# A change to a kernel

A Trainium2 kernel in raw Bass. Each change is traced through the code before it is run; then its result is given, and at the end why.

## The inputs

From the reference program:

~~~python
kernel_name = 'mk_prb_d1_jaxref_r8_848171'
_drawn_inputs = setup_inputs
def setup_inputs(seed: int=0):
    np.random.seed(seed)
    _w = jnp.asarray
    def _L0_attn_setup():
        import jax, jax.numpy as jnp
        import numpy as np
        HIDDEN = 512
        HEAD_DIM = 128
        N_Q_HEADS = 32
        N_KV_HEADS = 8
        SLIDING_WINDOW = 128
        ROPE_THETA = 10000.0
        BATCH, SEQ = (1, 256)
        def _rope(t, pos):
            d = t.shape[-1]
            half = d // 2
            inv_freq = ROPE_THETA ** (-jnp.arange(half, dtype=jnp.float32) / half)
            ang = pos[:, None].astype(jnp.float32) * inv_freq[None, :]
            cos = jnp.cos(ang)[None, :, None, :]
            sin = jnp.sin(ang)[None, :, None, :]
            t1, t2 = (t[..., :half], t[..., half:])
            return jnp.concatenate([t1 * cos - t2 * sin, t1 * sin + t2 * cos], axis=-1)
        key = jax.random.key(seed)
        ks = jax.random.split(key, 5)
        w_scale = HIDDEN ** (-0.5)
        return {'x': jax.random.normal(ks[0], (BATCH, SEQ, HIDDEN), jnp.float32), 'wq': jax.random.normal(ks[1], (HIDDEN, N_Q_HEADS * HEAD_DIM), jnp.float32) * w_scale, 'wk': jax.random.normal(ks[2], (HIDDEN, N_KV_HEADS * HEAD_DIM), jnp.float32) * w_scale, 'wv': jax.random.normal(ks[3], (HIDDEN, N_KV_HEADS * HEAD_DIM), jnp.float32) * w_scale, 'wo': jax.random.normal(ks[4], (N_Q_HEADS * HEAD_DIM, HIDDEN), jnp.float32) * w_scale}
    _L0_attn_in = _L0_attn_setup()
    def _L0_ffn_setup():
        import jax, jax.numpy as jnp
        import numpy as np
        H, FF = (512, 1792)
        B, S = (4, 256)
        key = jax.random.key(seed)
        ks = jax.random.split(key, 7)
        x = jax.random.normal(ks[0], (B, S, H), dtype=jnp.float32)
        gate_t = jax.random.randint(ks[1], (FF, H), -1, 2, dtype=jnp.int32)
        up_t = jax.random.randint(ks[2], (FF, H), -1, 2, dtype=jnp.int32)
        down_t = jax.random.randint(ks[3], (H, FF), -1, 2, dtype=jnp.int32)
        gate_s = jax.random.uniform(ks[4], (FF,), jnp.float32, 0.01, 0.1)
        up_s = jax.random.uniform(ks[5], (FF,), jnp.float32, 0.01, 0.1)
        down_s = jax.random.uniform(ks[6], (H,), jnp.float32, 0.01, 0.1)
        return {'x': x, 'gate_t': gate_t, 'up_t': up_t, 'down_t': down_t, 'gate_s': gate_s, 'up_s': up_s, 'down_s': down_s}
    _L0_ffn_in = _L0_ffn_setup()
    _d = {'L0_attn_x': _L0_attn_in['x'], 'L0_attn_wq': _L0_attn_in['wq'], 'L0_attn_wk': _L0_attn_in['wk'], 'L0_attn_wv': _L0_attn_in['wv'], 'L0_attn_wo': _L0_attn_in['wo'], 'L0_ffn_gate_t': _L0_ffn_in['gate_t'], 'L0_ffn_up_t': _L0_ffn_in['up_t'], 'L0_ffn_down_t': _L0_ffn_in['down_t'], 'L0_ffn_gate_s': _L0_ffn_in['gate_s'], 'L0_ffn_up_s': _L0_ffn_in['up_s'], 'L0_ffn_down_s': _L0_ffn_in['down_s']}
    _x0 = _d['L0_attn_x']
    _d['L0_attn_x'] = jax.random.normal(jax.random.fold_in(jax.random.key(seed), 1), (8, 256, 512), dtype=_x0.dtype)
    del _x0
    return _d
def setup_inputs(seed=0):
    import zlib
    import numpy as np
    out = dict(_drawn_inputs(seed))
    spreads = {}
    factors = {}
    for name, (base, spread) in spreads.items():
        noise = np.random.default_rng([zlib.crc32(name.encode()), seed]).standard_normal(out[name].shape)
        drawn = base * np.exp(spread * noise) if base else spread * noise
        out[name] = jnp.asarray(drawn.astype(out[name].dtype))
    for name, factor in factors.items():
        out[name] = (out[name] * factor).astype(out[name].dtype)
    return out
~~~

## The kernel

This version passes the check below. Parts that the changes do not touch are left out, as marked.

~~~python
from contextlib import ExitStack
import concourse.bass as bass
import numpy as np
from concourse import mybir
F32 = mybir.dt.float32
F32R = mybir.dt.float32r
I32 = mybir.dt.int32
BF16 = mybir.dt.bfloat16
ACT = mybir.ActivationFunctionType
ALU = mybir.AluOpType
AX = mybir.AxisListType
P = 128
BATCH, SEQ, HID = 8, 256, 512
TOKENS = BATCH * SEQ
FF = 1792
Q_HEADS, KV_HEADS, DH = 32, 8, 128
HALF = DH // 2
WINDOW = 128
THETA = 10000.0
EPS = 1e-5
SM_SCALE = DH ** -0.5
MASKED = -3.0e38
BIGGEST = 3.4e38
KB = HID // P
CHUNK = 512
CHUNKS = TOKENS // CHUNK
TB = CHUNK // P
G = Q_HEADS // KV_HEADS
FBLOCKS = FF // P
PAIRS = FBLOCKS // 2
TILES = TOKENS // P
K_TILE, Q_TILE, V_TILE, O_TILE = 0, 1, 1 + G, 2 + G
IN_TILES, W_TILES = 2 + G, 2 + 2 * G
RAW = 5
F_TILES = 6
def rope_tables():
    inv_freq = np.float32(THETA) ** (-np.arange(HALF, dtype=np.float32) / np.float32(HALF))
    angle = np.arange(SEQ, dtype=np.float32)[None, :] * inv_freq.astype(np.float32)[:, None]
    cos, sin = np.cos(angle), np.sin(angle)
    return np.concatenate([np.concatenate([cos, cos]), np.concatenate([-sin, sin])], axis=1).astype(np.float32)
# ... lines 41 to 48 left out
def block_kernel(nc, x, wq, wk, wv, wo, gate, up, down, gate_s, up_s, down_s, rope, masks, sides, ident, out):
    with ExitStack() as ctx:
        def sem(name):
            return ctx.enter_context(nc.semaphore(name))
        def tensors(stack, **shapes):
            return [stack.enter_context(nc.sbuf_tensor(n, s, d)) for n, (s, d) in shapes.items()]
        xt_hi, xt_lo, acc, rope_sb, mask_sb, side_sb, ident_sb = tensors(
            ctx, xt_hi=([P, KB, TOKENS], F32R), xt_lo=([P, KB, TOKENS], F32R),
            acc=([P, TILES, HID], F32), rope_sb=([P, 2, SEQ], F32), mask_sb=([P, 3 * P], F32),
            side_sb=([P, 2, P], F32), ident_sb=([P, P], F32))
        with ExitStack() as ff:
            (gu_hi, d_hi, d_lo, magnitudes, gu_lo, h_hi, h_lo, gs_sb, us_sb, ds_sb, fraw, stats, moments, var_eps,
             power, rstd, peaks, flags, xn, gated, h32) = tensors(
                ff, gu_hi=([P, 4, 512], F32R), d_hi=([P, 2, 512], F32R), d_lo=([P, 2, 512], F32R),
                magnitudes=([P, 4, 512], BF16), gu_lo=([P, 4, 512], F32R),
                h_hi=([P, 2, TOKENS], F32R), h_lo=([P, 2, TOKENS], F32R),
                gs_sb=([P, FBLOCKS], F32), us_sb=([P, FBLOCKS], F32), ds_sb=([P, HID], F32),
                fraw=([P, F_TILES, 512], I32),
                stats=([P, TILES, 6], F32),
                moments=([P, TILES, 2], F32), var_eps=([P, TILES], F32), power=([P, TB], F32),
                rstd=([P, TILES], F32), peaks=([P, 2], F32), flags=([P, 2], F32),
                xn=([P, 2, TB, HID], F32), gated=([P, 2, CHUNK], F32),
                h32=([P, 2, CHUNK], F32))
        (aw_hi, aw_lo, q_sb, k_sb, swap, vt_sb, v_hi, v_lo, s_late, s_early, pt_hi, pt_lo, at_hi, at_lo,
         negmax, sums, rsums, araw) = tensors(
            ctx, aw_hi=([P, W_TILES, 512], F32R), aw_lo=([P, W_TILES, 512], F32R),
            q_sb=([P, G, CHUNK], F32), k_sb=([P, 2, CHUNK], F32), swap=([P, 2, CHUNK], F32),
            vt_sb=([P, CHUNK], F32), v_hi=([P, TB, DH], F32R), v_lo=([P, TB, DH], F32R),
            s_late=([P, 2, G, 2 * P], F32), s_early=([P, 2, G, P], F32),
            pt_hi=([P, 3, G * P], F32R), pt_lo=([P, 3, G * P], F32R),
            at_hi=([P, 2, G * P], F32R), at_lo=([P, 2, G * P], F32R),
            negmax=([P, 2, 2 * G], F32), sums=([P, 2, 2 * G], F32), rsums=([P, 2, 2 * G], F32),
            araw=([P, RAW, 512], F32))
        scaled = xn[:].rearrange("p a t h -> p (a t) h")
        SCALED = 2 * TB
        bank = [ctx.enter_context(nc.psum_tensor(f"bank{i}", [P, 512], F32)) for i in range(8)]
        x_loaded = [[sem(f"x_loaded{c}_{t}") for t in range(TB)] for c in range(CHUNKS)]
        ident_loaded, scales_loaded, tables_loaded = sem("ident_loaded"), sem("scales_loaded"), sem("tables_loaded")
        stats_done, moments_done, eps_added = sem("stats_done"), sem("moments_done"), sem("eps_added")
        power_set, rstd_done, xn_done = sem("power_set"), sem("rstd_done"), sem("xn_done")
        xt_ready, xt_hi_done, xt_lo_done = sem("xt_ready"), sem("xt_hi_done"), sem("xt_lo_done")
        fraw_loaded = [sem(f"fraw_loaded{i}") for i in range(F_TILES)]
# ... lines 91 to 93 left out
        h_hi_done, h_lo_done = sem("h_hi_done"), sem("h_lo_done")
        down_ready, down_scaled, ff_added = sem("down_ready"), sem("down_scaled"), sem("ff_added")
        araw_loaded = [sem(f"araw_loaded{i}") for i in range(RAW)]
        aw_hi_done, aw_lo_done = sem("aw_hi_done"), sem("aw_lo_done")
        proj_ready, swapped, cos_done, sin_done, qk_done = (
            sem("proj_ready"), sem("swapped"), sem("cos_done"), sem("sin_done"), sem("qk_done"))
        vt_done, v_ready, v_hi_done, v_done = sem("vt_done"), sem("v_ready"), sem("v_hi_done"), sem("v_done")
        scores_ready, scores_used, exp_done = sem("scores_ready"), sem("scores_used"), sem("exp_done")
        rsums_done, probs_done = sem("rsums_done"), sem("probs_done")
        late_merged, pt_ready, pt_hi_done, pt_done = (
            sem("late_merged"), sem("pt_ready"), sem("pt_hi_done"), sem("pt_done"))
        hi_parted, lo_parted = sem("hi_parted"), sem("lo_parted")
        at_ready, at_hi_done, at_done = sem("at_ready"), sem("at_hi_done"), sem("at_done")
        wo_ready, wo_added, stored = sem("wo_ready"), sem("wo_added"), sem("stored")
        def in_pass(r, per_pass, item, before=0):
            return r * per_pass + (item + 1 + before)
        def in_step(g, c, per_step, item, before=0):
            return g * (CHUNKS * per_step) + (c * per_step + item + 1 + before)
        def puts_off(g, c):
            return isinstance(g, int) and (g, c) == (KV_HEADS - 1, CHUNKS - 2)
        def held(engine, count):
            return count if isinstance(count, int) else engine.to_reg(count)
        def tokens(c):
            return slice(c * CHUNK, (c + 1) * CHUNK)
        def f32(ap):
            return ap.bitcast(F32)
        def parted(pt):
            return [pt[:, i, :].rearrange("p (h i) -> p h i", h=G) for i in (1, 2)]
        def side(late):
            return side_sb[:, late:late + 1, :].broadcast_to([P, G, P])
        def weight_block(w, tile, kb):
            return w[:, tile, kb * P:(kb + 1) * P]
        def fw_hi(tile):
            return gu_hi[:, tile, :] if tile < 4 else d_hi[:, tile - 4, :]
        def fw_lo(tile):
            return gu_lo[:, tile, :] if tile < 4 else d_lo[:, tile - 4, :]
        GU = 2 * CHUNKS
        GATE_UP, DOWN = 0, 1
        PT_BANK = (5, 6)
        AT_BANK = 7
        block = ctx.enter_context(nc.Block())
        @block.sync
        def _(sp):
            x_v = x.rearrange("(c t p) h -> c p t h", c=CHUNKS, p=P)
            out_v = out.rearrange("(c t p) h -> c p t h", c=CHUNKS, p=P)
            def load_x(c):
                for t in range(TB):
                    sp.dma_start(acc[:, c * TB + t, :], x_v[c][:, t, :]).then_inc(x_loaded[c][t], 16)
            def load_ff(r, tile):
                src = (gate, up, gate, up, down, down)[tile]
                f = r * 2 + (0, 0, 1, 1, 0, 1)[tile]
                sp.dma_start(fraw[:, tile, :], src[f]).then_inc(fraw_loaded[tile], 16)
            load_x(0)
            sp.dma_start(ident_sb[:], ident).then_inc(ident_loaded, 16)
            for tile in (0, 1):
                load_ff(0, tile)
            load_x(1)
            for dst, src in ((gs_sb, gate_s), (us_sb, up_s)):
                sp.dma_start(dst[:], src).then_inc(scales_loaded, 16)
            sp.dma_start(ds_sb[:], down_s.partition_broadcast(P)).then_inc(scales_loaded, 16)
            load_x(2)
            for tile in (2, 3):
# ... lines 156 to 162 left out
            with sp.Fori(0, PAIRS - 1) as r:
                for tile in range(F_TILES):
                    sp.wait_ge(fw_lo_done, in_pass(r, F_TILES, tile))
                    load_ff(r + 1, tile)
            def load_attention(g, tile):
                slot = tile % RAW
                if tile == K_TILE:
                    src = wk[g]
                elif tile < V_TILE:
                    src = wq[g * G + (tile - Q_TILE)]
                elif tile == V_TILE:
                    src = wv[g]
                else:
                    src = wo[g * G + (tile - O_TILE)]
                sp.dma_start(araw[:, slot, :], src).then_inc(araw_loaded[slot], 16)
            sp.wait_ge(h_lo_done, GU * (PAIRS + 1))
            for tile in range(RAW):
                load_attention(0, tile)
            for tile in range(RAW, W_TILES):
                sp.wait_ge(aw_lo_done, tile - RAW + 1)
                load_attention(0, tile)
            with sp.Fori(0, KV_HEADS - 1) as g:
                for tile in range(W_TILES):
                    sp.wait_ge(aw_lo_done, g * W_TILES + (W_TILES + tile - RAW + 1))
                    load_attention(g + 1, tile)
            for c in range(CHUNKS):
                for t in range(TB):
                    sp.wait_ge(wo_added, in_step(KV_HEADS - 1, c, TB, t, TB))
                    sp.dma_start(out_v[c][:, t, :], acc[:, c * TB + t, :]).then_inc(stored, 16)
            sp.wait_ge(stored, 16 * TILES)
        @block.tensor
        def _(pe):
            def product(dst, w_hi, w_lo, x_hi, x_lo, first, last, w_lo_too=True, x_lo_too=True):
                passes = [(w_hi, x_hi)] + [(w_hi, x_lo)] * x_lo_too + [(w_lo, x_hi)] * w_lo_too
                for n, (w, v) in enumerate(passes):
                    mm = nc.tensor.matmul(dst, w, v, start=first and n == 0,
                                          stop=last and n == len(passes) - 1)
                return mm
            def transpose_rows(c):
                pe.wait_ge(xn_done, TB * (c + 1))
                for kb in range(KB):
                    n = c * KB + kb
# ... lines 205 to 247 left out
            def ff_pass(r, blocks):
                by_flag(r, GATE_UP, lambda with_lo: gates_and_ups(r, blocks, with_lo))
                by_flag(r, DOWN, lambda with_lo: downs(r, with_lo))
# ... lines 251 to 261 left out
            def project(g, c, j):
                if c == 0:
                    pe.wait_ge(aw_lo_done, g * W_TILES + (j + 1))
                if j >= 2:
                    pe.wait_ge(cos_done, in_step(g, c, 1 + G, j - 2))
# ... lines 267 to 269 left out
                last.then_inc(proj_ready, 1)
            def project_next(g, c, j):
                if j < 2:
                    pe.wait_ge(wo_added, in_step(g, c - 1, TB, 2 + j, TB))
                if c + 1 < CHUNKS:
                    project(g, c + 1, j)
                else:
                    project(g + 1, 0, j)
            def transpose_v():
                for t in range(TB):
                    last = nc.tensor.transpose(bank[AT_BANK][:, t * DH:(t + 1) * DH],
                                               vt_sb[:, t * P:(t + 1) * P], ident_sb[:])
                last.then_inc(v_ready, 1)
            def scores(g, c, b):
                if b == 0:
                    pe.wait_ge(qk_done, in_step(g, c, 1 + G, G))
                early, late = b * SEQ, b * SEQ + P
                keys = k_sb[:, c % 2, b * SEQ:(b + 1) * SEQ]
                for pair in range(G // 2):
                    pe.wait_ge(scores_used, in_step(g, c, 6, 3 * b + pair - 3, 6))
                    for h in (2 * pair, 2 * pair + 1):
                        last = nc.tensor.matmul(bank[2 + pair][:, (h % 2) * SEQ:(h % 2 + 1) * SEQ],
                                                q_sb[:, h, late:late + P], keys, start=True, stop=True)
                    last.then_inc(scores_ready, 1)
                pe.wait_ge(scores_used, in_step(g, c, 6, 3 * b - 1, 6))
                for h in range(G):
                    last = nc.tensor.matmul(bank[4][:, h * P:(h + 1) * P], q_sb[:, h, early:early + P],
                                            keys[:, 0:P], start=True, stop=True)
                last.then_inc(scores_ready, 1)
            def transpose_probs(g, c, b, late):
                n = 2 * b + late
                pe.wait_ge(probs_done, in_step(g, c, 4, n))
                pe.wait_ge(pt_done, in_step(g, c, 4, n - 2, 4))
                for h in range(G):
                    src = s_late[:, b, h, 0:P] if late else s_early[:, b, h, :]
                    last = nc.tensor.transpose(bank[PT_BANK[late]][:, h * P:(h + 1) * P], src, ident_sb[:])
                last.then_inc(pt_ready, 1)
# ... lines 307 to 322 left out
            def output(g, c, b, late, has_next):
                n = 2 * b + late
                pe.wait_ge(at_done, in_step(g, c, 4, n))
                if n == 0 and c == 0:
                    pe.wait_ge(aw_lo_done, g * W_TILES + W_TILES)
                if n >= 2:
                    pe.wait_ge(wo_added, in_step(g, c, TB, n - 2, TB))
                elif not has_next:
                    pe.wait_ge(wo_added, in_step(g, c - 1, TB, n + 2, TB))
                elif n == 0:
                    pe.wait_ge(cos_done, in_step(g, c + 1, 1 + G, G))
                else:
                    pe.wait_ge(vt_done, in_step(g, c + 1, 1, 0))
                for h in range(G):
                    last = product(bank[n % 2][:], at_hi[:, late, h * P:(h + 1) * P],
                                   at_lo[:, late, h * P:(h + 1) * P], aw_hi[:, O_TILE + h, :],
                                   aw_lo[:, O_TILE + h, :], h == 0, h == G - 1)
                last.then_inc(wo_ready, 1)
            def step(g, c, has_next):
                ng, nxt = (g, c + 1) if c + 1 < CHUNKS else (g + 1, 0)
                if has_next:
                    project_next(g, c, K_TILE)
                scores(g, c, 1)
                if has_next:
                    for h in range(G - 1):
                        project_next(g, c, Q_TILE + h)
                else:
                    output(g, c - 1, 1, 0, True)
                transpose_probs(g, c, 0, 0)
                transpose_probs(g, c, 0, 1)
                if not has_next:
                    output(g, c - 1, 1, 1, True)
# ... lines 355 to 368 left out
                if has_next:
                    scores(ng, nxt, 0)
                    pe.wait_ge(vt_done, in_step(g, c + 1, 1, 0))
                    pe.wait_ge(at_done, in_step(g, c, 4, 3))
                    transpose_v()
# ... lines 374 to 387 left out
        def _(act):
# ... lines 389 to 405 left out
            def ff_pass(r, has_next, with_rows=False):
                for n in range(GU):
                    if with_rows and n + 1 < CHUNKS:
                        xt_high(n + 1)
                    slot_read = held(act, in_pass(r, GU, n - 2, GU))
                    ready = held(act, in_pass(r, GU, n))
                    act.wait_ge(scales_loaded, 48)
                    act.wait_ge(gate_ready, ready)
                    act.wait_ge(h32_done, slot_read)
                    f = n // CHUNKS
                    nc.scalar.activation(gated[:, n % 2, :], bank[n % 2][:], ACT.Silu,
                                         scale=gs_sb[:, bass.ds(r * 2 + f, 1)]).then_inc(silu_done, 1)
                    if n > 0:
                        h_high(r, n - 1)
                    if with_rows and n == CHUNKS - 2:
                        find_peak(0, GATE_UP)
                    if n == CHUNKS + 1:
                        find_peak(r, DOWN)
                    if with_rows and n == 0:
                        for tile in (2, 3):
                            split_ff(0, tile)
                    if n == (1 if with_rows else 0):
                        for tile in (4, 5):
                            split_ff(r, tile)
                    if n == CHUNKS and has_next:
                        act.wait_ge(up_ready, in_pass(r, GU, n - 1))
                        for tile in (0, 1):
                            split_ff(r + 1, tile)
                h_high(r, GU - 1)
                if has_next:
                    act.wait_ge(up_ready, in_pass(r, GU, GU - 1))
                    for tile in (2, 3):
                        split_ff(r + 1, tile)
                    find_peak(r + 1, GATE_UP)
            for tile in (0, 1):
                split_ff(0, tile)
            xt_high(0)
            ff_pass(0, True, with_rows=True)
            with act.Fori(1, PAIRS - 1) as r:
                ff_pass(r, True)
            ff_pass(PAIRS - 1, False)
            def swap_halves(g, c, j):
                n = (1 + G) * c + j
                act.wait_ge(proj_ready, in_step(g, c, IN_TILES, j))
                if not (isinstance(g, int) and g == 0 and n < 2):
                    act.wait_ge(qk_done, in_step(g, c, 1 + G, j - 2))
                nc.scalar.activation(swap[0:HALF, n % 2, :], bank[j % 2][HALF:P, :], ACT.Copy)
                nc.scalar.activation(swap[HALF:P, n % 2, :], bank[j % 2][0:HALF, :],
                                     ACT.Copy).then_inc(swapped, 1)
            def copy_vt(g, c):
                act.wait_ge(proj_ready, in_step(g, c, IN_TILES, V_TILE))
                nc.scalar.activation(vt_sb[:], bank[V_TILE % 2][:], ACT.Copy).then_inc(vt_done, 1)
            def v_high(g, c):
                act.wait_ge(v_ready, in_step(g, c, 1, 0))
                nc.scalar.activation(v_hi[:].rearrange("p t d -> p (t d)"), bank[AT_BANK][:],
                                     ACT.Copy).then_inc(v_hi_done, 1)
            def exponentials(g, c, b, which):
                act.wait_ge(scores_used, in_step(g, c, 6, 3 * b + which, 6))
                heads = (0, 1, 2, 3) if which == 2 else (2 * which, 2 * which + 1)
                for h in heads:
                    s = s_early[:, b, h, :] if which == 2 else s_late[:, b, h, :]
                    col = h + (G if which == 2 else 0)
                    last = nc.scalar.activation(s, s, ACT.Exp, scale=-1.0, bias=negmax[:, b, col:col + 1],
                                                accum_out=sums[:, b, col:col + 1])
                last.then_inc(exp_done, 1)
            def pt_high(g, c, b, late):
                n = 2 * b + late
                act.wait_ge(pt_ready, in_step(g, c, 4, n))
                if b == 1:
                    act.wait_ge(at_ready, in_step(g, c, 4, late))
                nc.scalar.activation(pt_hi[:, late, :], bank[PT_BANK[late]][:],
                                     ACT.Copy).then_inc(pt_hi_done, 1)
            def at_high(g, c, b, late):
                n = 2 * b + late
                act.wait_ge(at_ready, in_step(g, c, 4, n))
                if b == 1:
                    act.wait_ge(wo_ready, in_step(g, c, TB, late))
                nc.scalar.activation(at_hi[:, late, :], bank[AT_BANK][:], ACT.Copy).then_inc(at_hi_done, 1)
            def step(g, c, has_next):
                ng, nxt = (g, c + 1) if c + 1 < CHUNKS else (g + 1, 0)
                for which in range(3):
                    exponentials(g, c, 0, which)
                if has_next:
                    swap_halves(ng, nxt, K_TILE)
                exponentials(g, c, 1, 0)
                exponentials(g, c, 1, 1)
                if has_next:
                    swap_halves(ng, nxt, Q_TILE)
                exponentials(g, c, 1, 2)
                if has_next:
                    swap_halves(ng, nxt, Q_TILE + 1)
                    swap_halves(ng, nxt, Q_TILE + 2)
                pt_high(g, c, 0, 0)
                pt_high(g, c, 0, 1)
                if has_next:
                    swap_halves(ng, nxt, Q_TILE + 3)
                at_high(g, c, 0, 0)
                if has_next:
                    copy_vt(ng, nxt)
                pt_high(g, c, 1, 0)
                at_high(g, c, 0, 1)
                pt_high(g, c, 1, 1)
                at_high(g, c, 1, 0)
                at_high(g, c, 1, 1)
                if has_next:
                    v_high(ng, nxt)
            for j in range(1 + G):
                swap_halves(0, 0, j)
            copy_vt(0, 0)
            v_high(0, 0)
            with act.Fori(0, KV_HEADS - 1) as g:
                for c in range(CHUNKS):
                    step(g, c, True)
            for c in range(CHUNKS):
                step(KV_HEADS - 1, c, c < CHUNKS - 1)
        @block.vector
        def _(dve):
# ... lines 523 to 538 left out
            def normalise(c):
                dve.wait_ge(rstd_done, c + 1)
                if c >= 2:
                    dve.wait_ge(xt_ready, KB * (c - 1))
                for t in range(TB):
                    tile = c * TB + t
                    nc.vector.tensor_scalar(xn[:, c % 2, t, :], acc[:, tile, :], moments[:, tile, 0:1],
                                            rstd[:, tile:tile + 1], ALU.subtract,
                                            ALU.mult).then_inc(xn_done, 1)
            def xt_low(c):
                for kb in range(KB):
                    dve.wait_ge(xt_hi_done, c * KB + kb + 1)
                    nc.vector.tensor_tensor(xt_lo[:, kb, tokens(c)], bank[4 + kb][:],
                                            f32(xt_hi[:, kb, tokens(c)]),
                                            ALU.subtract).then_inc(xt_lo_done, 1)
            def hidden(r, n):
                dve.wait_ge(silu_done, in_pass(r, GU, n, GU))
# ... lines 556 to 561 left out
            def split_ff(r, tile):
                dve.wait_ge(fw_hi_done, in_pass(r, F_TILES, tile))
                nc.vector.tensor_tensor(fw_lo(tile), fraw[:, tile, :], f32(fw_hi(tile)),
                                        ALU.subtract).then_inc(fw_lo_done, 1)
            def split_attention(g, tile):
                slot = tile % RAW
                dve.wait_ge(araw_loaded[slot], g * (16 * (W_TILES // RAW)) + (tile // RAW + 1) * 16)
                nc.vector.tensor_copy(aw_hi[:, tile, :], araw[:, slot, :]).then_inc(aw_hi_done, 1)
            def split_first(tile):
                split_attention(0, tile)
                dve.wait_ge(aw_hi_done, tile + 1)
                nc.vector.tensor_tensor(aw_lo[:, tile, :], araw[:, tile % RAW, :], f32(aw_hi[:, tile, :]),
                                        ALU.subtract).then_inc(aw_lo_done, 1)
            def ff_pass(r, has_next, with_rows=False):
                for n in range(GU):
                    if with_rows and n + 1 < CHUNKS:
                        xt_low(n + 1)
                        if n + 2 < CHUNKS:
                            normalise(n + 2)
                        if n + 3 < CHUNKS:
                            statistics(n + 3)
                    hidden(r, n)
                    if with_rows and n == 1:
                        for tile in (2, 3):
                            split_ff(0, tile)
                    if n == CHUNKS:
                        for tile in (4, 5):
                            split_ff(r, tile)
                    if n == CHUNKS + 1 and has_next:
                        for tile in (0, 1):
                            split_ff(r + 1, tile)
                for m in range(TILES):
                    if m == 2 and has_next:
                        for tile in (2, 3):
                            split_ff(r + 1, tile)
                    if m >= 8 and m % 2 == 0 and not has_next:
                        split_first(m // 2 - 4)
                    dve.wait_ge(down_ready, in_pass(r, TILES, m))
                    dve.wait_ge(ff_added, in_pass(r, TILES, m - SCALED, TILES))
                    nc.vector.tensor_tensor(scaled[:, m % SCALED, :], bank[4 + m % 4][:], ds_sb[:],
                                            ALU.mult).then_inc(down_scaled, 1)
# ... lines 603 to 610 left out
            dve.wait_ge(scales_loaded, 48)
            ff_pass(0, True, with_rows=True)
            with dve.Fori(1, PAIRS - 1) as r:
                ff_pass(r, True)
            ff_pass(PAIRS - 1, False)
            def rotated(dst_g, c, j):
                return k_sb[:, c % 2, :] if j == K_TILE else q_sb[:, j - Q_TILE, :]
            def halves(ap):
                return ap.rearrange("p (b s) -> p b s", s=SEQ)
            def times_cos(g, c, j):
                dve.wait_ge(swapped, in_step(g, c, 1 + G, j))
                cos = rope_sb[:, 0:1, :].broadcast_to([P, CHUNK // SEQ, SEQ])
                nc.vector.tensor_tensor(halves(rotated(g, c, j)), halves(bank[j % 2][:]), cos,
                                        ALU.mult).then_inc(cos_done, 1)
            def add_sin(g, c, j):
                dve.wait_ge(sin_done, in_step(g, c, 1 + G, j))
                dve.wait_ge(cos_done, in_step(g, c, 1 + G, j))
                n = (1 + G) * c + j
                nc.vector.tensor_tensor(rotated(g, c, j), rotated(g, c, j), swap[:, n % 2, :],
                                        ALU.add).then_inc(qk_done, 1)
            def v_low(g, c):
                dve.wait_ge(v_hi_done, in_step(g, c, 1, 0))
                nc.vector.tensor_tensor(v_lo[:].rearrange("p t d -> p (t d)"), bank[AT_BANK][:],
                                        f32(v_hi[:]).rearrange("p t d -> p (t d)"),
                                        ALU.subtract).then_inc(v_done, 1)
            def masked_scores(g, c, b):
                for which in range(3):
                    ready = held(dve, in_step(g, c, 6, 3 * b + which))
                    dve.wait_ge(tables_loaded, 48)
                    dve.wait_ge(scores_ready, ready)
                    heads = (0, 1, 2, 3) if which == 2 else (2 * which, 2 * which + 1)
                    for h in heads:
                        if which == 2:
                            src, mask = bank[4][:, h * P:(h + 1) * P], mask_sb[:, 0:P]
                            dst, col = s_early[:, b, h, :], G + h
                        else:
                            src = bank[2 + which][:, (h % 2) * SEQ:(h % 2 + 1) * SEQ]
                            dst, col, mask = s_late[:, b, h, :], h, mask_sb[:, P:3 * P]
                        last = nc.vector.tensor_tensor_reduce(
                            out=dst, in0=src, in1=mask, scale=-SM_SCALE, scalar=BIGGEST, op0=ALU.add,
                            op1=ALU.min, accum_out=negmax[:, b, col:col + 1])
                    last.then_inc(scores_used, 1)
# ... lines 653 to 655 left out
            def pt_low(g, c, b, late):
                n = 2 * b + late
                dve.wait_ge(pt_hi_done, in_step(g, c, 4, n))
                nc.vector.tensor_tensor(pt_lo[:, late, :], bank[PT_BANK[late]][:], f32(pt_hi[:, late, :]),
                                        ALU.subtract).then_inc(pt_done, 1)
            def part_low(g, c, b):
                dve.wait_ge(pt_done, in_step(g, c, 4, 2 * b + 1, 4))
                early_keys, late_keys = parted(pt_lo)
                nc.vector.tensor_tensor(late_keys, f32(early_keys), side(1), ALU.mult)
                nc.vector.tensor_tensor(early_keys, f32(early_keys), side(0), ALU.mult).then_inc(lo_parted, 1)
            def at_low(g, c, b, late):
                dve.wait_ge(at_hi_done, in_step(g, c, 4, 2 * b + late))
                nc.vector.tensor_tensor(at_lo[:, late, :], bank[AT_BANK][:], f32(at_hi[:, late, :]),
                                        ALU.subtract).then_inc(at_done, 1)
            def add_output(g, c, n):
                dve.wait_ge(wo_ready, in_step(g, c, TB, n))
                tile = c * TB + n
                nc.vector.tensor_tensor(acc[:, tile, :], bank[n % 2][:], acc[:, tile, :],
                                        ALU.add).then_inc(wo_added, 1)
            def step(g, c, has_next):
                ng, nxt = (g, c + 1) if c + 1 < CHUNKS else (g + 1, 0)
                refill = c == CHUNKS - 2 and not (isinstance(g, int) and g == KV_HEADS - 1)
                def rotate_first(j):
                    times_cos(ng, nxt, j)
                    if refill:
                        split_attention(g + 1, j)
# ... lines 682 to 692 left out
                    rotate_first(Q_TILE)
                    rotate_first(Q_TILE + 1)
                reciprocals(g, c, 1)
                if has_next:
                    add_sin(ng, nxt, Q_TILE)
                    rotate_first(Q_TILE + 2)
                pt_low(g, c, 0, 0)
                if has_next:
                    add_sin(ng, nxt, Q_TILE + 1)
                pt_low(g, c, 0, 1)
                part_low(g, c, 0)
                if not has_next:
                    add_output(g, c - 1, 3)
                if has_next:
                    rotate_first(Q_TILE + 3)
                at_low(g, c, 0, 0)
                if has_next:
                    add_sin(ng, nxt, Q_TILE + 2)
                    add_sin(ng, nxt, Q_TILE + 3)
                pt_low(g, c, 1, 0)
                at_low(g, c, 0, 1)
                pt_low(g, c, 1, 1)
                part_low(g, c, 1)
                add_output(g, c, 0)
                at_low(g, c, 1, 0)
                add_output(g, c, 1)
                if not puts_off(g, c):
                    add_output(g, c, 2)
                at_low(g, c, 1, 1)
                if has_next:
# ... lines 723 to 729 left out
            for j in range(1 + G):
                times_cos(0, 0, j)
                if j < IN_TILES - 4:
                    split_first(4 + j)
                s = swap[:, j % 2, :]
                sin = rope_sb[:, 1:2, :].broadcast_to([P, CHUNK // SEQ, SEQ])
                nc.vector.tensor_tensor(halves(s), halves(s), sin, ALU.mult).then_inc(sin_done, 1)
                add_sin(0, 0, j)
            masked_scores(0, 0, 0)
            v_low(0, 0)
            with dve.Fori(0, KV_HEADS - 1) as g:
                for c in range(CHUNKS):
                    step(g, c, True)
            for c in range(CHUNKS):
                step(KV_HEADS - 1, c, c < CHUNKS - 1)
        @block.gpsimd
        def _(pool):
# ... lines 747 to 759 left out
            def ff_pass(r, has_next, first=False):
                for n in range(GU):
                    if first and n == 2:
                        spread_peak(GATE_UP, 1)
                    if n == CHUNKS + 2:
                        spread_peak(DOWN, in_pass(r, 2, 1))
                    pool.wait_ge(h_hi_done, in_pass(r, GU, n))
                    cols = (slice(None), n // CHUNKS, tokens(n % CHUNKS))
                    nc.gpsimd.tensor_tensor(h_lo[cols], h32[:, n % 2, :], f32(h_hi[cols]),
                                            ALU.subtract).then_inc(h_lo_done, 1)
                for m in range(TILES):
                    if m == 4 and has_next:
                        spread_peak(GATE_UP, in_pass(r + 1, 2, 0))
                    pool.wait_ge(down_scaled, in_pass(r, TILES, m, TILES))
                    pool.wait_ge(ff_added, in_pass(r, TILES, m - TILES, TILES))
                    nc.gpsimd.tensor_tensor(acc[:, m, :], acc[:, m, :], scaled[:, m % SCALED, :],
                                            ALU.add).then_inc(ff_added, 1)
            pool.wait_ge(xn_done, TILES)
            ff_pass(0, True, first=True)
            with pool.Fori(1, PAIRS - 1) as r:
                ff_pass(r, True)
            ff_pass(PAIRS - 1, False)
            def split_attention(g, tile):
                pool.wait_ge(aw_hi_done, g * W_TILES + (tile + 1))
                nc.gpsimd.tensor_tensor(aw_lo[:, tile, :], araw[:, tile % RAW, :], f32(aw_hi[:, tile, :]),
                                        ALU.subtract).then_inc(aw_lo_done, 1)
            def times_sin(g, c, j):
                n = (1 + G) * c + j
                pool.wait_ge(swapped, in_step(g, c, 1 + G, j))
                s = swap[:, n % 2, :].rearrange("p (b s) -> p b s", s=SEQ)
                sin = rope_sb[:, 1:2, :].broadcast_to([P, CHUNK // SEQ, SEQ])
                nc.gpsimd.tensor_tensor(s, s, sin, ALU.mult).then_inc(sin_done, 1)
            def normalise(g, c, b):
                pool.wait_ge(rsums_done, in_step(g, c, 2, b))
                def r(cols):
                    return rsums[:, b, cols].unsqueeze(2).broadcast_to([P, G, P])
                early, late = s_early[:, b, :, :], s_late[:, b, :, 0:P]
                nc.gpsimd.tensor_tensor(early, early, r(slice(G, 2 * G)), ALU.mult).then_inc(probs_done, 1)
                nc.gpsimd.tensor_tensor(late, late, s_late[:, b, :, P:2 * P], ALU.add).then_inc(late_merged, 1)
                pool.wait_ge(late_merged, in_step(g, c, 2, b))
                nc.gpsimd.tensor_tensor(late, late, r(slice(0, G)), ALU.mult).then_inc(probs_done, 1)
            def part_high(g, c, b):
                pool.wait_ge(pt_hi_done, in_step(g, c, 4, 2 * b + 1))
# ... lines 803 to 835 left out
def kernel(L0_attn_x, L0_attn_wq, L0_attn_wk, L0_attn_wv, L0_attn_wo, L0_ffn_gate_t, L0_ffn_up_t,
# ... lines 837 to 842 left out
    def rows(w):
        return np.ascontiguousarray(w).reshape(-1, P, HID)
# ... lines 845 to 862 left out
    aps = [nc.dram_tensor(n, a.shape, mybir.dt.from_np(a.dtype), kind="ExternalInput").ap()
           for n, a in data.items()]
    out = nc.dram_tensor("out", (TOKENS, HID), F32, kind="ExternalOutput").ap()
# ... lines 866 to 869 left out
~~~

## The check

Each version is built for the chip and then run in the instruction-level simulator with its race detector on. The run must end, and the outputs must be finite and agree with the reference within bounds. A version can fail by a data race, a semaphore race, a deadlock, NaN or inf, wrong values, a read of memory that it has not written, or a refusal by the build. The simulator fills memory that was never written with NaN and refuses most reads of bytes that still belong to an earlier tile.

## Change 1, to the kernel above

~~~diff
--- before.py
+++ after.py
@@ -31,7 +31,7 @@
 TILES = TOKENS // P
 K_TILE, Q_TILE, V_TILE, O_TILE = 0, 1, 1 + G, 2 + G
 IN_TILES, W_TILES = 2 + G, 2 + 2 * G
-RAW = 5
+RAW = 4
 F_TILES = 6
 def rope_tables():
     inv_freq = np.float32(THETA) ** (-np.arange(HALF, dtype=np.float32) / np.float32(HALF))
@@ -69,11 +69,16 @@
                 rstd=([P, TILES], F32), peaks=([P, 2], F32), flags=([P, 2], F32),
                 xn=([P, 2, TB, HID], F32), gated=([P, 2, CHUNK], F32),
                 h32=([P, 2, CHUNK], F32))
-        (aw_hi, aw_lo, q_sb, k_sb, swap, vt_sb, v_hi, v_lo, s_late, s_early, pt_hi, pt_lo, at_hi, at_lo,
+        with ExitStack() as same_place:
+            _, _, q_lo_space = tensors(
+                same_place, above_hi=([P, W_TILES, 512], F32R), above_lo=([P, W_TILES, 512], F32R),
+                q_lo_space=([P, G, CHUNK], F32R))
+        (aw_hi, aw_lo, q_sb, q_hi, k_sb, k_hi, k_lo, swap, v_hi, v_lo, s_late, s_early, pt_hi, pt_lo, at_hi, at_lo,
          negmax, sums, rsums, araw) = tensors(
             ctx, aw_hi=([P, W_TILES, 512], F32R), aw_lo=([P, W_TILES, 512], F32R),
-            q_sb=([P, G, CHUNK], F32), k_sb=([P, 2, CHUNK], F32), swap=([P, 2, CHUNK], F32),
-            vt_sb=([P, CHUNK], F32), v_hi=([P, TB, DH], F32R), v_lo=([P, TB, DH], F32R),
+            q_sb=([P, G, CHUNK], F32), q_hi=([P, G, TB // 2, P], F32R),
+            k_sb=([P, CHUNK], F32), k_hi=([P, CHUNK], F32R), k_lo=([P, CHUNK], F32R),
+            swap=([P, 2, CHUNK], F32), v_hi=([P, TB, DH], F32R), v_lo=([P, TB, DH], F32R),
             s_late=([P, 2, G, 2 * P], F32), s_early=([P, 2, G, P], F32),
             pt_hi=([P, 3, G * P], F32R), pt_lo=([P, 3, G * P], F32R),
             at_hi=([P, 2, G * P], F32R), at_lo=([P, 2, G * P], F32R),
@@ -81,6 +86,9 @@
             araw=([P, RAW, 512], F32))
         scaled = xn[:].rearrange("p a t h -> p (a t) h")
         SCALED = 2 * TB
+        vt_sb = swap[:, 1, :]
+        q_late, q_lo = [q[:].rearrange("p h (b s) -> p h b s", s=SEQ)[:, :, :, P:SEQ]
+                        for q in (q_sb, q_lo_space)]
         bank = [ctx.enter_context(nc.psum_tensor(f"bank{i}", [P, 512], F32)) for i in range(8)]
         x_loaded = [[sem(f"x_loaded{c}_{t}") for t in range(TB)] for c in range(CHUNKS)]
         ident_loaded, scales_loaded, tables_loaded = sem("ident_loaded"), sem("scales_loaded"), sem("tables_loaded")
@@ -97,6 +105,7 @@
         aw_hi_done, aw_lo_done = sem("aw_hi_done"), sem("aw_lo_done")
         proj_ready, swapped, cos_done, sin_done, qk_done = (
             sem("proj_ready"), sem("swapped"), sem("cos_done"), sem("sin_done"), sem("qk_done"))
+        qk_hi_done, qk_lo_done = sem("qk_hi_done"), sem("qk_lo_done")
         vt_done, v_ready, v_hi_done, v_done = sem("vt_done"), sem("v_ready"), sem("v_hi_done"), sem("v_done")
         scores_ready, scores_used, exp_done = sem("scores_ready"), sem("scores_used"), sem("exp_done")
         rsums_done, probs_done = sem("rsums_done"), sem("probs_done")
@@ -127,6 +136,8 @@
             return gu_hi[:, tile, :] if tile < 4 else d_hi[:, tile - 4, :]
         def fw_lo(tile):
             return gu_lo[:, tile, :] if tile < 4 else d_lo[:, tile - 4, :]
+        def tiles_of_slot(slot):
+            return len(range(slot, W_TILES, RAW))
         GU = 2 * CHUNKS
         GATE_UP, DOWN = 0, 1
         PT_BANK = (5, 6)
@@ -183,7 +194,9 @@
                 load_attention(0, tile)
             with sp.Fori(0, KV_HEADS - 1) as g:
                 for tile in range(W_TILES):
-                    sp.wait_ge(aw_lo_done, g * W_TILES + (W_TILES + tile - RAW + 1))
+                    before = (W_TILES + tile - RAW if tile >= RAW
+                              else tile + RAW * (tiles_of_slot(tile) - 1))
+                    sp.wait_ge(aw_lo_done, g * W_TILES + (before + 1))
                     load_attention(g + 1, tile)
             for c in range(CHUNKS):
                 for t in range(TB):
@@ -283,18 +296,18 @@
             def scores(g, c, b):
                 if b == 0:
                     pe.wait_ge(qk_done, in_step(g, c, 1 + G, G))
-                early, late = b * SEQ, b * SEQ + P
-                keys = k_sb[:, c % 2, b * SEQ:(b + 1) * SEQ]
+                    pe.wait_ge(qk_lo_done, in_step(g, c, 1 + G // 2, G // 2))
+                early, keys = b * SEQ, slice(b * SEQ, (b + 1) * SEQ)
                 for pair in range(G // 2):
                     pe.wait_ge(scores_used, in_step(g, c, 6, 3 * b + pair - 3, 6))
                     for h in (2 * pair, 2 * pair + 1):
-                        last = nc.tensor.matmul(bank[2 + pair][:, (h % 2) * SEQ:(h % 2 + 1) * SEQ],
-                                                q_sb[:, h, late:late + P], keys, start=True, stop=True)
+                        last = product(bank[2 + pair][:, (h % 2) * SEQ:(h % 2 + 1) * SEQ], q_hi[:, h, b, :],
+                                       q_lo[:, h, b, :], k_hi[:, keys], k_lo[:, keys], True, True)
                     last.then_inc(scores_ready, 1)
                 pe.wait_ge(scores_used, in_step(g, c, 6, 3 * b - 1, 6))
                 for h in range(G):
                     last = nc.tensor.matmul(bank[4][:, h * P:(h + 1) * P], q_sb[:, h, early:early + P],
-                                            keys[:, 0:P], start=True, stop=True)
+                                            k_sb[:, early:early + P], start=True, stop=True)
                 last.then_inc(scores_ready, 1)
             def transpose_probs(g, c, b, late):
                 n = 2 * b + late
@@ -340,12 +353,10 @@
                 last.then_inc(wo_ready, 1)
             def step(g, c, has_next):
                 ng, nxt = (g, c + 1) if c + 1 < CHUNKS else (g + 1, 0)
-                if has_next:
-                    project_next(g, c, K_TILE)
                 scores(g, c, 1)
                 if has_next:
-                    for h in range(G - 1):
-                        project_next(g, c, Q_TILE + h)
+                    for j in range(Q_TILE + G - 1):
+                        project_next(g, c, j)
                 else:
                     output(g, c - 1, 1, 0, True)
                 transpose_probs(g, c, 0, 0)
@@ -445,16 +456,29 @@
                 ff_pass(r, True)
             ff_pass(PAIRS - 1, False)
             def swap_halves(g, c, j):
-                n = (1 + G) * c + j
                 act.wait_ge(proj_ready, in_step(g, c, IN_TILES, j))
-                if not (isinstance(g, int) and g == 0 and n < 2):
+                if j >= 2:
                     act.wait_ge(qk_done, in_step(g, c, 1 + G, j - 2))
-                nc.scalar.activation(swap[0:HALF, n % 2, :], bank[j % 2][HALF:P, :], ACT.Copy)
-                nc.scalar.activation(swap[HALF:P, n % 2, :], bank[j % 2][0:HALF, :],
+                elif not (isinstance(g, int) and (g, c) == (0, 0)):
+                    if j == 0:
+                        act.wait_ge(qk_done, in_step(g, c, 1 + G, -1))
+                    else:
+                        act.wait_ge(v_ready, in_step(g, c, 1, -1))
+                nc.scalar.activation(swap[0:HALF, j % 2, :], bank[j % 2][HALF:P, :], ACT.Copy)
+                nc.scalar.activation(swap[HALF:P, j % 2, :], bank[j % 2][0:HALF, :],
                                      ACT.Copy).then_inc(swapped, 1)
             def copy_vt(g, c):
                 act.wait_ge(proj_ready, in_step(g, c, IN_TILES, V_TILE))
-                nc.scalar.activation(vt_sb[:], bank[V_TILE % 2][:], ACT.Copy).then_inc(vt_done, 1)
+                act.wait_ge(qk_done, in_step(g, c, 1 + G, V_TILE - 2))
+                nc.scalar.activation(vt_sb, bank[V_TILE % 2][:], ACT.Copy).then_inc(vt_done, 1)
+            def keys_high(g, c):
+                act.wait_ge(qk_done, in_step(g, c, 1 + G, K_TILE))
+                nc.scalar.activation(k_hi[:], k_sb[:], ACT.Copy).then_inc(qk_hi_done, 1)
+            def queries_high(g, c, pair):
+                act.wait_ge(qk_done, in_step(g, c, 1 + G, Q_TILE + 2 * pair + 1))
+                for h in (2 * pair, 2 * pair + 1):
+                    last = nc.scalar.activation(q_hi[:, h, :, :], q_late[:, h, :, :], ACT.Copy)
+                last.then_inc(qk_hi_done, 1)
             def v_high(g, c):
                 act.wait_ge(v_ready, in_step(g, c, 1, 0))
                 nc.scalar.activation(v_hi[:].rearrange("p t d -> p (t d)"), bank[AT_BANK][:],
@@ -494,6 +518,7 @@
                 exponentials(g, c, 1, 2)
                 if has_next:
                     swap_halves(ng, nxt, Q_TILE + 1)
+                    keys_high(ng, nxt)
                     swap_halves(ng, nxt, Q_TILE + 2)
                 pt_high(g, c, 0, 0)
                 pt_high(g, c, 0, 1)
@@ -501,8 +526,11 @@
                     swap_halves(ng, nxt, Q_TILE + 3)
                 at_high(g, c, 0, 0)
                 if has_next:
+                    queries_high(ng, nxt, 0)
                     copy_vt(ng, nxt)
                 pt_high(g, c, 1, 0)
+                if has_next:
+                    queries_high(ng, nxt, 1)
                 at_high(g, c, 0, 1)
                 pt_high(g, c, 1, 1)
                 at_high(g, c, 1, 0)
@@ -511,7 +539,12 @@
                     v_high(ng, nxt)
             for j in range(1 + G):
                 swap_halves(0, 0, j)
+                if j == Q_TILE + 1:
+                    keys_high(0, 0)
+                if j == Q_TILE + 2:
+                    queries_high(0, 0, 0)
             copy_vt(0, 0)
+            queries_high(0, 0, 1)
             v_high(0, 0)
             with act.Fori(0, KV_HEADS - 1) as g:
                 for c in range(CHUNKS):
@@ -565,7 +598,7 @@
                                         ALU.subtract).then_inc(fw_lo_done, 1)
             def split_attention(g, tile):
                 slot = tile % RAW
-                dve.wait_ge(araw_loaded[slot], g * (16 * (W_TILES // RAW)) + (tile // RAW + 1) * 16)
+                dve.wait_ge(araw_loaded[slot], g * (16 * tiles_of_slot(slot)) + (tile // RAW + 1) * 16)
                 nc.vector.tensor_copy(aw_hi[:, tile, :], araw[:, slot, :]).then_inc(aw_hi_done, 1)
             def split_first(tile):
                 split_attention(0, tile)
@@ -614,7 +647,7 @@
                 ff_pass(r, True)
             ff_pass(PAIRS - 1, False)
             def rotated(dst_g, c, j):
-                return k_sb[:, c % 2, :] if j == K_TILE else q_sb[:, j - Q_TILE, :]
+                return k_sb[:] if j == K_TILE else q_sb[:, j - Q_TILE, :]
             def halves(ap):
                 return ap.rearrange("p (b s) -> p b s", s=SEQ)
             def times_cos(g, c, j):
@@ -625,9 +658,17 @@
             def add_sin(g, c, j):
                 dve.wait_ge(sin_done, in_step(g, c, 1 + G, j))
                 dve.wait_ge(cos_done, in_step(g, c, 1 + G, j))
-                n = (1 + G) * c + j
-                nc.vector.tensor_tensor(rotated(g, c, j), rotated(g, c, j), swap[:, n % 2, :],
+                nc.vector.tensor_tensor(rotated(g, c, j), rotated(g, c, j), swap[:, j % 2, :],
                                         ALU.add).then_inc(qk_done, 1)
+            def keys_low(g, c):
+                dve.wait_ge(qk_hi_done, in_step(g, c, 1 + G // 2, 0))
+                nc.vector.tensor_tensor(k_lo[:], k_sb[:], f32(k_hi[:]), ALU.subtract).then_inc(qk_lo_done, 1)
+            def queries_low(g, c, pair):
+                dve.wait_ge(qk_hi_done, in_step(g, c, 1 + G // 2, 1 + pair))
+                for h in (2 * pair, 2 * pair + 1):
+                    last = nc.vector.tensor_tensor(q_lo[:, h, :, :], q_late[:, h, :, :],
+                                                   f32(q_hi[:, h, :, :]), ALU.subtract)
+                last.then_inc(qk_lo_done, 1)
             def v_low(g, c):
                 dve.wait_ge(v_hi_done, in_step(g, c, 1, 0))
                 nc.vector.tensor_tensor(v_lo[:].rearrange("p t d -> p (t d)"), bank[AT_BANK][:],
@@ -696,6 +737,7 @@
                 if has_next:
                     add_sin(ng, nxt, Q_TILE)
                     rotate_first(Q_TILE + 2)
+                    keys_low(ng, nxt)
                 pt_low(g, c, 0, 0)
                 if has_next:
                     add_sin(ng, nxt, Q_TILE + 1)
@@ -709,10 +751,13 @@
                 if has_next:
                     add_sin(ng, nxt, Q_TILE + 2)
                     add_sin(ng, nxt, Q_TILE + 3)
+                    queries_low(ng, nxt, 0)
                 pt_low(g, c, 1, 0)
                 at_low(g, c, 0, 1)
                 pt_low(g, c, 1, 1)
                 part_low(g, c, 1)
+                if has_next:
+                    queries_low(ng, nxt, 1)
                 add_output(g, c, 0)
                 at_low(g, c, 1, 0)
                 add_output(g, c, 1)
@@ -735,6 +780,11 @@
                 sin = rope_sb[:, 1:2, :].broadcast_to([P, CHUNK // SEQ, SEQ])
                 nc.vector.tensor_tensor(halves(s), halves(s), sin, ALU.mult).then_inc(sin_done, 1)
                 add_sin(0, 0, j)
+                if j == Q_TILE + 1:
+                    keys_low(0, 0)
+                if j == Q_TILE + 2:
+                    queries_low(0, 0, 0)
+            queries_low(0, 0, 1)
             masked_scores(0, 0, 0)
             v_low(0, 0)
             with dve.Fori(0, KV_HEADS - 1) as g:
@@ -784,9 +834,8 @@
                 nc.gpsimd.tensor_tensor(aw_lo[:, tile, :], araw[:, tile % RAW, :], f32(aw_hi[:, tile, :]),
                                         ALU.subtract).then_inc(aw_lo_done, 1)
             def times_sin(g, c, j):
-                n = (1 + G) * c + j
                 pool.wait_ge(swapped, in_step(g, c, 1 + G, j))
-                s = swap[:, n % 2, :].rearrange("p (b s) -> p b s", s=SEQ)
+                s = swap[:, j % 2, :].rearrange("p (b s) -> p b s", s=SEQ)
                 sin = rope_sb[:, 1:2, :].broadcast_to([P, CHUNK // SEQ, SEQ])
                 nc.gpsimd.tensor_tensor(s, s, sin, ALU.mult).then_inc(sin_done, 1)
             def normalise(g, c, b):
~~~

### Trace

1. Hunks in order.
- `RAW = 4`: `araw` slots, `araw_loaded`.
- Allocation: `same_place` opens and closes around `above_hi`, `above_lo`, `q_lo_space`; `vt_sb` loses its tensor; `q_hi`, `k_hi`, `k_lo` are new; `k_sb` is single.
- `vt_sb = swap[:, 1, :]`; `q_late`, `q_lo` views; semaphores `qk_hi_done`, `qk_lo_done`; `tiles_of_slot`.
- SP: reload wait count.
- PE: `scores` splits late products into three passes (banks 2, 3); the K projection moves behind `scores(g, c, 1)`.
- ACT: `swap_halves` uses slot `j % 2` with new waits; `copy_vt` gains a wait; `keys_high`, `queries_high`.
- DVE: `split_attention` count, `k_sb[:]`, `keys_low`, `queries_low`. Pool: `times_sin` slot.

2. `araw`, W_TILES = 10. Slots 0 and 1 hold three tiles (0,4,8; 1,5,9), slots 2 and 3 hold two. For the next g, tile 0 waits `g*10 + 9` (tile 8), tile 1 `+10`, tile 2 `+7`, tile 3 `+8`; tile 4 waits `g*10 + 11`, tile 0 of g+1. The DVE threshold for g=1, tile 4 is 48+32 = 80, the fifth load of slot 0. The counts close. Whether tile 4 could stall at `rotate_first(Q_TILE + 3)` depends on the pool's split of tile 0, whose place in the pool's step is left out.

3. Is swap reuse ordered? Slot 0 carries j = 0, 2, 4; slot 1 carries j = 1, 3, then V. j=0 waits `in_step(g, c, 1 + G, -1)`: for (0,1) that is 5, all of chunk 0's adds. j=1 waits `v_ready` 1, the transpose that read `vt_sb`. `copy_vt` waits `qk_done` for j=3, slot 1's last reader. Within the attention phase it closes.

4. `q_lo` sits on the bytes of `q_late`, since `above_hi` and `above_lo` have the sizes of `aw_hi` and `aw_lo`. `queries_low` overwrites the late columns in place after `queries_high` has read them: `dve.wait_ge(qk_hi_done, in_step(g, c, 1 + G // 2, 1 + pair))`. That wait chains through `qk_done`, so DVE's own add has landed too. Early columns stay intact for bank 4. The new operands are F32R pairs as elsewhere, in SBUF, on ACT and DVE.

5. Single `k_sb`, `k_hi`, `k_lo`: is chunk 0's K still read while chunk 1's is written? The K projection now follows `scores(g, c, 1)`; the Trainium skill's TensorE page says MATMULs start and complete in program order, so `proj_ready` comes after those reads and `times_cos` waits `swapped` after it. `qk_lo_done` item 2 covers all three splits before `scores`.

6. Cycles: `queries_low(…, 1)` follows `part_low(g, c, 1)` on DVE, and PE's next `scores` needs it. The printed `pe.wait_ge(at_done, in_step(g, c, 4, 3))` right after `scores(ng, nxt, 0)` puts the attends before that call, so PE does not hold them back. ACT's `copy_vt` wait on j=3 needs DVE's `at_low(g, c, 0, 0)`, whose `at_high` is issued earlier. No printed cycle.

7. Space in bytes per partition. Base: 3×32768 + 2048 + 1536 + 1024 + 512 = 103424. Attention before: 106688, total 210112. After: +4096 `q_hi`, −2048 `k_sb`, +4096 `k_hi`/`k_lo`, −2048 `vt_sb`, −2048 `araw` = +2048, total 212160. Against 208 KiB = 212992 there are 832 bytes left. The Trainium skill's SBUF page gives that limit only as approximate.

8. The `ff` stack is closed before the attention tensors are placed, so both share bytes from offset 0 above the base. Does the shifted layout keep its lifetimes? FF offsets (small paddings aside): `gu_hi` 0, `d_hi` 8192, `d_lo` 12288, `magnitudes` 16384, `gu_lo` 20480, `h_hi` 28672, `h_lo` 45056–61440, `gs_sb`, `us_sb`, then `ds_sb` about 61568–63616, `fraw` to about 75904, statistics, `xn`/`scaled` about 76640–93024, `gated`, `h32` to about 101216.

9. Attention offsets before: `q_sb` 40960, `k_sb` 49152, `swap` 53248–57344, `vt_sb` 57344, `v_hi` 59392, `v_lo` 61440, `s_late` 63488, `s_early` 71680–75776, `pt_hi` 75776. So `swap` lay inside `h_lo`, whose reader is PE, ahead of the projections. Only `v_lo`, written by DVE itself, covered most of `ds_sb`, and `s_early` ended before `scaled`.

10. After: `q_hi` 49152, `k_sb` 53248, `k_hi` 55296, `k_lo` 57344, `swap` 59392–63488, `v_hi` 63488, `v_lo` 65536, `s_late` 67584–75776, `s_early` 75776–79872, `pt_hi` 79872. `araw` starts at 100544, over `h32`'s tail only; SP's `h_lo_done` wait covers that. `swap` slot 1 is now 61440–63488, on `ds_sb`.

11. Is ACT's first slot 1 write ordered after DVE's last `ds_sb` read? DVE reads it in `nc.vector.tensor_tensor(scaled[:, m % SCALED, :], bank[4 + m % 4][:], ds_sb[:],` up to m = 15 of the last pass. ACT's `swap_halves(0, 0, 1)` waits only `proj_ready` 2; the new `elif not (isinstance(g, int) and (g, c) == (0, 0))` skips the rest. PE's `project(0, 0, 1)` waits `aw_lo_done` 2, which `split_first(1)` gives at m = 10, ahead of that trip's multiply. Projections use banks 0 and 1, not the down banks 4 to 7, so bank reuse adds no wait on the last multiplies. Down tile 15 can be finished on PE while DVE has yet to multiply it. Thus the reads of the last trips have no printed order against the ACT write.

12. Second place: `s_early` now covers `scaled` slot 0 and part of slot 1. Pool reads these at m = 8 and 9 in `acc[:, m, :], scaled[:, m % SCALED, :]`. DVE's m = 15 waits `ff_added` only for m = 7. `masked_scores(0, 0, 0)` then waits `tables_loaded` and `scores_ready`; the prologue's sine product is on DVE, so no pool increment intervenes. That write is also unordered, though pool would usually be far ahead.

13. Unseen: `downs`, three lines of `project`, PE's prologue and the DVE lines before the last pass. The passing layout needed no such wait, and the diff adds none.

14. Weighing: steps 2 to 6 close within attention, and space fits narrowly. The shifted layout puts `swap` slot 1 on live `ds_sb` at the change of phase, met before the `s_early` overlap. Stale-by-chance values are possible, but the unordered access pair comes first. A data race is the forecast.

Verdict before the run: it fails with a data race (chance of passing: 14 in 100).

### Result

The version failed with a data race.

~~~text
RaceCondition: Single-core race (core 0)
WRITE(swap) without proper synchronization with prior op READ(ds_sb) which is DVE instruction #286, but this WRITE is only synchronized with DVE instructions through #278.
Prior Instruction I-5257 : DVE TensorTensor wait:S[ff_added]>=120 out=[dt.float32@xn_set+3584:[[4096, 128], [1, 512]]] in=[dt.float32@bank7_set:[[512, 128], [1, 512]], dt.float32@ds_sb_set:[[512, 128], [1, 512]]] op=AluOpType.mult  update:S[down_scaled]++1
Current Instruction I-3959 : ACT Activation wait:S[proj_ready]>=2 out=[dt.float32@swap_set+512:[[1024, 64], [1, 512]]] in=[dt.float32@bank1_set+32768:[[512, 64], [1, 512]], 0, 1, 0] func=ActivationFunctionType.Copy 
~~~

## Trying a fix

Step 11 found this: DVE #286, waiting `ff_added` 120, is trip m = 15 reading `ds_sb`; I-3959 writes `swap` slot 1 after only `proj_ready` 2. Waiting for Pool's final `ff_added`, 16 × 8 = 128, orders that read and step 12's `scaled` reads together.

~~~diff
--- before.py
+++ after.py
@@ -538,4 +538,5 @@
                 if has_next:
                     v_high(ng, nxt)
+            act.wait_ge(ff_added, TILES * (PAIRS + 1))
             for j in range(1 + G):
                 swap_halves(0, 0, j)
~~~

Pool's m = 15 add follows `down_scaled` 128, so the wait covers every `ds_sb` read. `swapped` carries that order to DVE before `masked_scores`, covering `s_early` too. No printed feed-forward wait needs attention work from ACT, so no cycle appears. The count rests on the one-pass offset that the printed 120 confirms. Space is unchanged. The left-out Pool order around tile 4's reload, and later accesses never reached in the first run, remain the main risks. Chance of passing: 80 in 100.

The patched version passed the check.

The pass confirms that one count of 128 closes the reported race and ends without deadlock; the patched version was not run on a chip. The wait cures the fault. For `ds_sb` alone it is more order than needed, since `down_scaled` 128 would do, but Pool's count also covers `s_early` over `scaled`. The 16 counts of `ff_added` ahead of the first pass come from left-out lines.

## Why change 1 failed

The rule comes from the message and the Trainium skill's architecture page: engines are ordered only through semaphores, so an address reused by another engine needs a chain from its last accesses to its new writer.

In the passing kernel `swap` lay inside `h_lo`, and DVE-written `v_lo` and `s_late` covered `ds_sb`.

A chip can be harmed: ACT may overwrite the down scales while DVE reads them (not run).

The trace in hindsight. Step 11 decided it. The layouts in steps 7 to 10, the load counts in step 2 and the swap waits in step 3 hold on a recount. Step 11's "so bank reuse adds no wait on the last multiplies" rested on the left-out `downs`. Counting compute instructions back from m = 15, the message puts the ordered point at m = 11, one trip past `aw_lo_done` 2; likely down tile 15's reuse of bank 7 gives that. Trips 12 to 15 stay unordered. Step 12's overlap was reported by no run and rests on the printed lines alone. The pass settles the narrow space fit for the build, and no deadlock was met in its run.

To carry over. When tensors are added to, removed from or resized in a stack that reuses a closed phase's bytes, recompute every later offset. For each new overlap, find the semaphore chain from each engine's last access to the old tensor to every engine's first write of the new one, the same engine's included on ACT, DVE and Pool unless an explicit drain of that engine stands between.
